# Expert slot loop: row gather prefetch distance raised from three slots to four, with the pool, tensor and vector engine semaphore counts adjusted

A Trainium2 kernel in raw Bass, reviewed for correctness before it was run.

## The reference

~~~python
import numpy as np
import jax
import jax.numpy as jnp
def _softmax(x, axis=-1):
    return jax.nn.softmax(x, axis=axis)
def _gelu(x):
    return jax.nn.gelu(x, approximate=True)
def _silu(x):
    return jax.nn.silu(x)
def _sigmoid(x):
    return jax.nn.sigmoid(x)
def _layernorm(x, axis=-1, eps=1e-05):
    m = jnp.mean(x, axis=axis, keepdims=True)
    v = jnp.var(x, axis=axis, keepdims=True)
    return (x - m) / jnp.sqrt(v + eps)
def _scatter_add(tgt, idx, src, axis=0):
    return tgt.at[idx].add(src)
def _segment_sum(src, seg, n):
    return jax.ops.segment_sum(src, seg, n)
kernel_name = 'mk_adj_ffn_d2_adj_r2_b4b8c9'
def setup_inputs(seed: int=0):
    np.random.seed(seed)
    _w = jnp.asarray
    def _rec_inputs():
        import jax
        import jax.numpy as jnp
        _gk = jax.random.key(seed)
        x = -0.0002928 + 1 * jax.random.normal(jax.random.fold_in(_gk, 1), (4096, 256), jnp.float32)
        _w = (1.0 + jnp.arange(4096, dtype=jnp.float32)) ** (-0.5)
        _w = _w / _w.mean()
        _pij = jnp.clip(0.00195312 * _w[:, None] * _w[None, :], 0.0, 1.0)
        _a = jax.random.uniform(jax.random.fold_in(_gk, 2), (4096, 4096)) < _pij
        _a = jnp.logical_or(_a, jnp.eye(4096, dtype=bool))
        _af = _a.astype(jnp.float32)
        adj = _af
        return (x, adj)
    x, adj = _rec_inputs()
    def _L0_gnn_setup():
        import jax, jax.numpy as jnp
        import numpy as np
        N = 4096
        F_IN = 256
        F_OUT = 256
        DENSITY = 0.01
        key = jax.random.key(seed)
        k_x, k_adj, k_w, k_b = jax.random.split(key, 4)
        input_features = jax.random.normal(k_x, (N, F_IN), dtype=jnp.float32)
        adj = (jax.random.uniform(k_adj, (N, N)) < DENSITY).astype(jnp.float32)
        idx = jnp.arange(N)
        adj = adj.at[idx, idx].set(1.0)
        W = jax.random.normal(k_w, (F_IN, F_OUT), dtype=jnp.float32) / np.sqrt(F_IN)
        b = jax.random.normal(k_b, (F_OUT,), dtype=jnp.float32) * 0.01
        return {'input_features': input_features, 'adj': adj, 'W': W, 'b': b}
    _L0_gnn_all = _L0_gnn_setup()
    _L0_gnn_in = {k: v for k, v in _L0_gnn_all.items() if k in ('W', 'b')}
    del _L0_gnn_all
    def _L0_ffn_setup():
        import jax, jax.numpy as jnp
        import numpy as np
        D_MODEL, D_FF, N_EXPERTS, TOP_K = (256, 1024, 8, 2)
        key = jax.random.key(seed)
        ks = jax.random.split(key, 7)
        B, S = (2, 1024)
        x = jax.random.normal(ks[0], (B, S, D_MODEL), dtype=jnp.float32)
        s1 = 1.0 / np.sqrt(D_MODEL)
        s2 = 1.0 / np.sqrt(D_FF)
        Wg = jax.random.normal(ks[1], (D_MODEL, N_EXPERTS), dtype=jnp.float32) * s1
        bg = jnp.zeros((N_EXPERTS,), dtype=jnp.float32)
        W1 = jax.random.normal(ks[2], (N_EXPERTS, D_MODEL, D_FF), dtype=jnp.float32) * s1
        b1 = jax.random.normal(ks[3], (N_EXPERTS, D_FF), dtype=jnp.float32) * s1
        W2 = jax.random.normal(ks[4], (N_EXPERTS, D_FF, D_MODEL), dtype=jnp.float32) * s2
        b2 = jax.random.normal(ks[5], (N_EXPERTS, D_MODEL), dtype=jnp.float32) * s2
        return {'x': x, 'Wg': Wg, 'bg': bg, 'W1': W1, 'b1': b1, 'W2': W2, 'b2': b2}
    _L0_ffn_all = _L0_ffn_setup()
    _L0_ffn_in = {k: v for k, v in _L0_ffn_all.items() if k in ('Wg', 'bg', 'W1', 'b1', 'W2', 'b2')}
    del _L0_ffn_all
    def _L1_gnn_setup():
        import jax, jax.numpy as jnp
        import numpy as np
        AVG_DEG = 32
        key = jax.random.key(seed)
        k1, k2, k3 = jax.random.split(key, 3)
        N, D_IN, D_OUT = (4096, 256, 256)
        x = jax.random.normal(k1, (N, D_IN), dtype=jnp.float32)
        u = jax.random.uniform(k2, (N, N), dtype=jnp.float32)
        A = (u < AVG_DEG / (2.0 * N)).astype(jnp.float32)
        A = A + A.T
        A = jnp.clip(A, 0.0, 1.0) * (1.0 - jnp.eye(N, dtype=jnp.float32))
        W = jax.random.normal(k3, (D_OUT, D_IN), dtype=jnp.float32) * (1.0 / np.sqrt(D_IN))
        b = jnp.zeros((D_OUT,), dtype=jnp.float32)
        return {'x': x, 'A': A, 'W': W, 'b': b}
    _L1_gnn_all = _L1_gnn_setup()
    _L1_gnn_in = {k: v for k, v in _L1_gnn_all.items() if k in ('W', 'b')}
    del _L1_gnn_all
    def _L1_ffn_setup():
        import jax, jax.numpy as jnp
        import numpy as np
        MARK_AX = 0
        OPCODE_BASE = 16
        OP_SHL = OPCODE_BASE + 23
        OP_SHR = OPCODE_BASE + 24
        ALU_LO = 64
        ALU_HI = 80
        AX_CARRY_LO = 96
        OUTPUT_LO = 128
        OUTPUT_HI = 144
        B, SEQ, D = (8, 16384, 256)
        key = jax.random.key(seed)
        ks = jax.random.split(key, 6)
        x = jax.random.uniform(ks[0], (B, SEQ, D), dtype=jnp.float32) * 0.4
        mark = (jax.random.uniform(ks[1], (B, SEQ)) < 0.75).astype(jnp.float32)
        op_sel = jax.random.randint(ks[2], (B, SEQ), 0, 3)
        lo = jax.random.randint(ks[3], (B, SEQ), 0, 16)
        hi = jax.random.randint(ks[4], (B, SEQ), 0, 16)
        sa = jax.random.randint(ks[5], (B, SEQ), 0, 16)
        oh = lambda idx: jax.nn.one_hot(idx, 16, dtype=jnp.float32)
        x = x.at[..., MARK_AX].set(mark)
        x = x.at[..., OP_SHL].set((op_sel == 1).astype(jnp.float32))
        x = x.at[..., OP_SHR].set((op_sel == 2).astype(jnp.float32))
        x = x.at[..., ALU_LO:ALU_LO + 16].set(oh(lo))
        x = x.at[..., ALU_HI:ALU_HI + 16].set(oh(hi))
        x = x.at[..., AX_CARRY_LO:AX_CARRY_LO + 16].set(oh(sa))
        return {'x_bd': x}
    _L1_ffn_all = _L1_ffn_setup()
    _L1_ffn_in = {k: v for k, v in _L1_ffn_all.items() if k in ()}
    del _L1_ffn_all
    return {'x': x, 'adj': adj, 'L0_gnn_W': _L0_gnn_in['W'], 'L0_gnn_b': _L0_gnn_in['b'], 'L0_ffn_Wg': _L0_ffn_in['Wg'], 'L0_ffn_bg': _L0_ffn_in['bg'], 'L0_ffn_W1': _L0_ffn_in['W1'], 'L0_ffn_b1': _L0_ffn_in['b1'], 'L0_ffn_W2': _L0_ffn_in['W2'], 'L0_ffn_b2': _L0_ffn_in['b2'], 'L1_gnn_W': _L1_gnn_in['W'], 'L1_gnn_b': _L1_gnn_in['b']}
def reference(x, adj, L0_gnn_W, L0_gnn_b, L0_ffn_Wg, L0_ffn_bg, L0_ffn_W1, L0_ffn_b1, L0_ffn_W2, L0_ffn_b2, L1_gnn_W, L1_gnn_b):
    import jax
    import jax.numpy as jnp
    def _L0_gnn_ref(input_features, adj, W, b):
        import jax, jax.numpy as jnp
        import numpy as np
        N = 4096
        F_IN = 256
        F_OUT = 256
        DENSITY = 0.01
        A = (adj != 0).astype(input_features.dtype)
        hidden = input_features @ W + b
        deg = jnp.sum(A, axis=0)
        return A @ hidden / deg[:, None]
    def _L0_ffn_ref(x, Wg, bg, W1, b1, W2, b2):
        import jax, jax.numpy as jnp
        import numpy as np
        D_MODEL, D_FF, N_EXPERTS, TOP_K = (256, 1024, 8, 2)
        B, S, D = x.shape
        xt = x.reshape(B * S, D)
        gate_logits = xt @ Wg + bg
        gate_scores = jax.nn.softmax(gate_logits, axis=-1)
        topk_scores, topk_idx = jax.lax.top_k(gate_scores, TOP_K)
        topk_scores = topk_scores / jnp.sum(topk_scores, axis=-1, keepdims=True)
        combine = jnp.sum(jax.nn.one_hot(topk_idx, N_EXPERTS, dtype=xt.dtype) * topk_scores[..., None], axis=1)
        h = jax.nn.gelu(jnp.einsum('td,edf->etf', xt, W1) + b1[:, None, :], approximate=False)
        expert_out = jnp.einsum('etf,efd->etd', h, W2) + b2[:, None, :]
        out = jnp.einsum('te,etd->td', combine, expert_out)
        return out.reshape(B, S, D)
    def _L1_gnn_ref(x, A, W, b):
        import jax, jax.numpy as jnp
        import numpy as np
        AVG_DEG = 32
        N = A.shape[0]
        A_t = A + jnp.eye(N, dtype=A.dtype)
        deg = jnp.sum(A_t, axis=1)
        d_inv_sqrt = jnp.where(deg > 0, jax.lax.rsqrt(deg), 0.0)
        adj_norm = A_t * d_inv_sqrt[:, None] * d_inv_sqrt[None, :]
        h = adj_norm @ x
        out = h @ W.T + b
        return jax.nn.relu(out)
    def _L1_ffn_ref(x_bd):
        import jax, jax.numpy as jnp
        import numpy as np
        MARK_AX = 0
        OPCODE_BASE = 16
        OP_SHL = OPCODE_BASE + 23
        OP_SHR = OPCODE_BASE + 24
        ALU_LO = 64
        ALU_HI = 80
        AX_CARRY_LO = 96
        OUTPUT_LO = 128
        OUTPUT_HI = 144
        B, SEQ, D = (8, 16384, 256)
        hot = x_bd > 0.5
        first16 = lambda off: jnp.argmax(hot[..., off:off + 16], axis=-1).astype(jnp.int32)
        lo = first16(ALU_LO)
        hi = first16(ALU_HI)
        sa = first16(AX_CARRY_LO)
        val = lo + 16 * hi
        shl = jnp.left_shift(val, sa) & 255
        shr = jnp.right_shift(val, sa)
        mark = hot[..., MARK_AX]
        is_shl = hot[..., OP_SHL]
        is_shr = jnp.logical_and(hot[..., OP_SHR], jnp.logical_not(is_shl))
        act_shl = jnp.logical_and(mark, is_shl)
        act_shr = jnp.logical_and(mark, is_shr)
        active = jnp.logical_or(act_shl, act_shr)
        res = jnp.where(act_shl, shl, jnp.where(act_shr, shr, 0))
        res = jnp.clip(res, 0, 255)
        rlo = res & 15
        rhi = res >> 4
        amp = 2.0 * active.astype(x_bd.dtype)
        add_lo = amp[..., None] * jax.nn.one_hot(rlo, 16, dtype=x_bd.dtype)
        add_hi = amp[..., None] * jax.nn.one_hot(rhi, 16, dtype=x_bd.dtype)
        out = x_bd.at[..., OUTPUT_LO:OUTPUT_LO + 16].add(add_lo)
        out = out.at[..., OUTPUT_HI:OUTPUT_HI + 16].add(add_hi)
        return out
    x = x + _L0_gnn_ref(_layernorm(x, axis=-1), adj, L0_gnn_W, L0_gnn_b)
    x = x + _L0_ffn_ref(_layernorm(x, axis=-1)[None], L0_ffn_Wg, L0_ffn_bg, L0_ffn_W1, L0_ffn_b1, L0_ffn_W2, L0_ffn_b2)[0]
    x = x + _L1_gnn_ref(_layernorm(x, axis=-1), adj, L1_gnn_W, L1_gnn_b)
    x = x + _L1_ffn_ref(_layernorm(x, axis=-1)[None])[0]
    return x
_drawn_inputs = setup_inputs
def setup_inputs(seed=0):
    import zlib
    import numpy as np
    out = dict(_drawn_inputs(seed))
    spreads = {'L0_ffn_bg': (0.0, 0.1), 'L1_gnn_b': (0.0, 0.1)}
    factors = {}
    for name, (base, spread) in spreads.items():
        noise = np.random.default_rng([zlib.crc32(name.encode()), seed]).standard_normal(out[name].shape)
        drawn = base * np.exp(spread * noise) if base else spread * noise
        out[name] = jnp.asarray(drawn.astype(out[name].dtype))
    for name, factor in factors.items():
        out[name] = (out[name] * factor).astype(out[name].dtype)
    return out
~~~

## The kernel before

This version passed the check below.

Parts that the change does not touch are left out, as marked.

~~~python
import concourse.bass as bass
from concourse import mybir
P = 128
T = 4096
NT = T // P
D = 256
DC = D // P
F = 1024
FC = F // P
E = 8
G = 8
NG = NT // G
SWEEP = 1024
NS = T // SWEEP
OT = SWEEP // P
RING = 8
NJG = NT // RING
RING2 = 16
EARLY = 4
HALF_SWEEP = 512
IB = SWEEP // HALF_SWEEP
SLOT = 256
SR = SLOT // P
MAX_SLOTS = (2 * T + E * (SLOT - 1)) // SLOT
MAX_PAIRS = (MAX_SLOTS + 1) // 2
BLOCKS = 2 * MAX_PAIRS * SR
WS = 64.0
YS = 256.0
EPS = 1e-5
# ... lines 30 to 33 left out
ALU = mybir.AluOpType
ACT = mybir.ActivationFunctionType
AX = mybir.AxisListType.X
ds = bass.ds
UNITS = 2 * E * DC
W2_UNIT0 = E * DC
LATE_UNIT0 = 28
LATE_ROWS_UNIT = 24
MIDDLE_RING = 4
LAST_SLOT = 2 * MAX_PAIRS
ROW = D + E
HOTS = 4
XN_RING = 8
FLAG = 1.875
SUM_SCALE = 0.25
# ... lines 49 to 61 left out
def program(nc, x, adjT, W0, b0, Wg, bg, W1, b1t, W2, b2, WL, bL, identity, upper, out):
    ln_rows = nc.dram_tensor("ln_rows", [T + P, ROW], F32, kind="Internal").ap()
    x_rows = nc.dram_tensor("x_rows", [T + P, D], F32, kind="Internal").ap()
    end = nc.sbuf_usable_end - 32
    bottom = -(-nc.sbuf_base // 64) * 64
    X_AT = (end - NT * D * 4) // 64 * 64
    W_AT = X_AT + NT * D * 4 - UNITS * 2 * 1024 * 2
    size = {F32: 4, F16: 2, I32: 4, I16: 2}
    class Region:
        def __init__(self, at, top):
            self.at, self.top = at, top
        def __call__(self, name, shape, dt):
# ... lines 74 to 77 left out
            self.at += -(-n // 64) * 64
            assert self.at <= self.top, (name, self.at, self.top)
            return t
    keep = Region(bottom, W_AT)
# ... lines 82 to 115 left out
    dinv = keep("dinv", [P, NT], F32)
    tokens = keep("tokens", [P, BLOCKS + 4 * SR], I32)
    gates = keep("gates", [P, BLOCKS], F32)
    shift1 = gates[:, 0:NT]
# ... lines 120 to 131 left out
    WORK_AT = keep.at
# ... lines 133 to 137 left out
    AFTER_AGG = work.at
    HALF_UNIT = 512
# ... lines 140 to 144 left out
    LATE_AT = W_AT - 16384
    adj_early = [Region(LATE_AT + k * 4096, W_AT)(f"adj_early{k}", [P, SWEEP], F32) for k in range(EARLY)]
    W2_u = W2.rearrange("e (h f p) d -> (e h) p f d", p=P, f=FC // 2)
    pb = [nc.alloc_psum_tensor(f"bank{i}", [P, 512], F32) for i in range(8)]
    sems = {}
    def sem(name):
        if name not in sems:
            sems[name] = nc.alloc_semaphore(name)
# ... lines 153 to 178 left out
    SUM_AT = w.at
# ... lines 180 to 182 left out
    SUMS_END = w.at
# ... lines 184 to 186 left out
    SHARED_AT = w.at
# ... lines 188 to 204 left out
    blk_hot = [w(f"blk_hot{i}", [P, HOTS, BLOCKS], F16) for i in range(2)]
    chosen16 = [w(f"chosen16{k}", [P, NT, E], F16) for k in range(2)]
    mix = w("mix", [P, NT, E], F32)
    running = w("running", [P, NT + 1, E], F32)
    best = [w(f"best{k}", [P, NT], F32) for k in range(2)]
    nearest = w("nearest", [P, NT], F32)
    end_at = w("end_at", [P, E], F32)
    base = w("base", [P, E], F32)
    lack = running[:, :, :].rearrange("p n e -> p (n e)")[:, 0:BLOCKS]
    one = w("one", [P, NT], F32)
    gap = w("gap", [P, NT], F32)
    gap_exp = w("gap_exp", [P, NT], F32)
    blk = w("blk", [P, 2, NT], F32)
    row = w("row", [P, 2, NT], F32)
    logit, key, score = (pb[i][:, 0:NT * E].rearrange("p (n e) -> p n e", e=E) for i in (3, 4, 5))
    count_ps = pb[6][:, 0:P]
    past = pb[6][:, P:P + 2 * MAX_PAIRS * E].rearrange("p (s e) -> p s e", e=E)
    lack_ps = pb[5][:, 0:BLOCKS]
    same_blk = [pb[k][:, 0:HOTS * BLOCKS].rearrange("p (q b) -> p q b", b=BLOCKS) for k in (4, 3)]
    inside = pb[0][:, 0:NT * E].rearrange("p (n e) -> p n e", e=E)
    total = pb[1][:, 0:NT * E].rearrange("p (n e) -> p n e", e=E)
    small = iter(range(0, 512, NT))
    gap_top = pb[7][:, (at := next(small)):at + NT]
    share = [pb[7][:, (at := next(small)):at + NT] for k in range(3)]
    place_f = [pb[7][:, (at := next(small)):at + NT] for k in range(2)]
    place_i = [pb[7][:, (at := next(small)):at + NT].bitcast(I32) for k in range(2)]
    blk_i = [pb[7][:, (at := next(small)):at + NT].bitcast(I32) for k in range(2)]
    need_i = pb[7][:, (at := next(small)):at + E].bitcast(I32)
    need = pb[7][:, (at := next(small)):at + E]
    slots_f = pb[7][:, (at := next(small)):at + 2 * MAX_PAIRS]
    w1_v = w1_flat.rearrange("p (h a t) f -> p a t h f", h=2, t=2)
    weights = [(ident[:, :], identity),
               (w_f[:, 0, :, :], W0.rearrange("(c p) n -> p c n", p=P)),
               (w_f[:, 1, :, :], WL.rearrange("(c p) n -> p c n", p=P)),
               (w0_end[:, :], W0[D - 1:D, :].partition_broadcast(P)),
               (wg_sb[:, :, :], Wg.rearrange("(c p) n -> p c n", p=P)),
               (wg_end[:, :], Wg[D - 1:D, :].partition_broadcast(P))]
    consts = [(before[:, :], upper),
              (bL_all[:, :], bL.rearrange("(a n) -> a n", a=1).partition_broadcast(P)),
              (bg_all[:, :], bg.rearrange("(a n) -> a n", a=1).partition_broadcast(P)),
              (b1_sb[:, :], b1t)]
    x_v = x.rearrange("(n p) d -> p n d", p=P)
    adj_v = adjT.rearrange("(j p) i -> j p i", p=P)
    W1_unit = W1.rearrange("e (c p) f -> (e c) p f", p=P)
    mine = lambda s: pb[4 * (s % 2):4 * (s % 2) + 4]
    other = lambda s: pb[4 * ((s + 1) % 2):4 * ((s + 1) % 2) + 4]
    late = other(NS - 1) + mine(NS - 1)
    LAST = D - 1
    BIG = 3.0e38
    UNIT_AT = {}
    for s, at in ((0, range(5, 30, 8)), (1, range(4, 30, 5)), (2, range(4, 30, 5))):
        for j in at:
            UNIT_AT[s, j] = len(UNIT_AT)
    assert len(UNIT_AT) == W2_UNIT0 and NS == 4 and RING == G
    def unit_out(u, h):
        return w1_v[:, u, h, :, :]
    def unit_in(t):
        return unit_f[t][:, :].rearrange("p (h f) -> p h f", h=2)
    def middle_stage(u):
        return stage[(u - W2_UNIT0) % MIDDLE_RING]
    def place(n):
        return rows_early[:, n % 4, :] if n < NT // 2 else rows_late[:, n - NT // 2, :]
    def out_row(n, first_tile, tiles, table):
        return table[n * P:(n + tiles) * P, :].rearrange("(n p) d -> p n d", p=P)
    def over_tiles(ap):
        return ap.unsqueeze(1).broadcast_to([P, NT, E])
    def over_experts(ap):
        return ap.unsqueeze(2).broadcast_to([P, NT, E])
    AHEAD = 3
    w = Region(WORK_AT, LATE_AT)
    rows = w("rows", [P, SR, ROW], F32)
    rows_end = w.at
    warm_row = Region(WORK_AT + 8192, LATE_AT)("warm_row", [P, D], F32)
    first_tokens = keep("first_tokens", [P, AHEAD * SR], I32)
    def gather(pool, indices, at):
        for r in range(SR):
            pool.indirect_dma_start(rows[:, r, :], None, ln_rows[:, :],
                                    bass.IndirectOffsetOnAxis(ap=indices[:, at + r:at + r + 1], axis=0)
                                    ).then_inc(sem("rows_loaded"), 16)
    XT_FROM, XT_EACH, ROWS_OUT_AT, ROWS_OUT_LAST = 20, 3, 4, 20
    PIECES = ((0, 2), (2, 6), (8, 8), (16, 8), (24, 8))
    with nc.Block() as block:
        @block.sync
        def _(sp):
            def load_unit(u):
                sp.wait_ge(sem("unit_lo"), u + 1)
                sp.dma_start(unit_f[u % 2][:, :], W1_unit[u]).then_inc(sem(f"unit_loaded{u % 2}"), 16)
            for s in range(NS):
                for j in range(NT):
                    sp.wait_ge(sem("adj_used"), s * NT + j + 1)
                    sp.wait_ge(sem("deg_ready"), s * NT + j + 1)
                    sp.dma_start(adj_f[j % RING][:, :], adj_v[j, :, s * SWEEP:(s + 1) * SWEEP]).then_inc(sem(f"adj_full{j % RING}"), 16)
                    if (s, j) == (0, 3):
                        for dst, src in weights:
                            sp.dma_start(dst, src).then_inc(sem("weights_loaded"), 16)
                    if (s, j) in UNIT_AT:
                        load_unit(UNIT_AT[s, j])
                if s == 0:
                    for dst, src in consts:
                        sp.dma_start(dst, src).then_inc(sem("consts_loaded"), 16)
            def store_x1(g):
                sp.wait_ge(sem("x1_ready"), (g + 1) * G)
                sp.dma_start(x_rows[g * G * P:(g + 1) * G * P, :].rearrange("(n p) d -> p n d", p=P), agg[:, g * G:(g + 1) * G, :]
                             ).then_inc(sem("x1_stored"), 16)
            def store_rows(g):
                sp.wait_ge(sem("rows_lo_ready"), (g + 1) * G)
                k = g * G - NT // 2
                sp.dma_start(ln_rows[g * G * P:(g + 1) * G * P, 0:D].rearrange("(n p) d -> p n d", p=P), rows_late[:, k:k + G, :].bitcast(F32)
                             ).then_inc(sem("late_stored"), 16)
            def load_middle_unit(u):
                k = u - W2_UNIT0
                if k >= MIDDLE_RING:
                    sp.wait_ge(sem("middle_lo"), k - MIDDLE_RING + 1)
                sp.dma_start(middle_stage(u)[:, :].rearrange("p (f d) -> p f d", d=D), W2_u[k]
                             ).then_inc(sem(f"middle_loaded{k % MIDDLE_RING}"), 16)
            for k in range(4):
                sp.wait_ge(sem("adj_used"), 3 * NT + 29 + k + RING)
                sp.wait_ge(sem("deg_ready"), 3 * NT + 29 + k + RING)
                load_middle_unit(W2_UNIT0 + k)
            for g in range(2):
                store_x1(g)
            for k in range(4, 6):
                load_middle_unit(W2_UNIT0 + k)
            store_x1(2)
            for k in range(6, 8):
                load_middle_unit(W2_UNIT0 + k)
            store_rows(2)
            store_x1(3)
            for k in range(8, 10):
                load_middle_unit(W2_UNIT0 + k)
            store_rows(3)
            for k in range(2):
                sp.wait_ge(sem(f"early_stored{k}"), 16 * (NT // 8))
            for k in range(UNITS - LATE_UNIT0):
                sp.dma_start(late_stage[k][:, :].rearrange("p (f d) -> p f d", d=D), W2_u[LATE_UNIT0 - W2_UNIT0 + k]
                             ).then_inc(sem("late_loaded"), 16)
            for u in range(W2_UNIT0 + 10, LATE_UNIT0):
# ... lines 342 to 349 left out
        def _(pool):
# ... lines 351 to 363 left out
            def split_row(n):
                pool.wait_ge(sem("hid_hi_ready"), n + 1)
                pool.tensor_tensor(feat0[:, n, 1, 0:LAST], xn_ring[:, n % XN_RING, 0:LAST], feat0[:, n, 0, 0:LAST], ALU.subtract
                                   ).then_inc(sem("hid_lo_ready"), 1)
            pool.sem_inc(sem("hid_lo_ready"), 2)
            for n in range(NT):
                split_row(n)
# ... lines 371 to 424 left out
            pool.wait_ge(sem("tokens_ready"), 1)
            pool.tensor_copy(first_tokens[:, :], tokens[:, 0:AHEAD * SR]).then_inc(sem("token_ready"), 1)
            pool.wait_ge(sem("token_ready"), 1)
            gather(pool, first_tokens, 0)
            pool.wait_ge(sem("warmed"), 16)
        @block.vector
        def _(v):
            v.sem_inc(sem("unit_lo"), 2)
            v.sem_inc(sem("agg_taken"), 4)
            st = Steps(v, sem("v_norm0"))
            var, r, t1, t2, root = norm0
# ... lines 436 to 619 left out
            for k in range(G + 1):
                if k % 4 == 0 and k < G:
                    degrees(2 * G + k, 4)
                if k < G:
# ... lines 624 to 693 left out
            BATCHES = 2 * NT // HOTS
# ... lines 695 to 716 left out
            st.did(v.scalar_tensor_tensor(out=tokens[:, 0:BLOCKS], in0=found, scalar=float(T // 2), in1=lack,
                                          op0=ALU.add, op1=ALU.add))
            st.did(v.tensor_scalar(tokens[:, BLOCKS:BLOCKS + 4 * SR], spare[:, 0:1].broadcast_to([P, 4 * SR]), float(T // 2), None, ALU.add))
            st.wait()
            v.sem_inc(sem("tokens_ready"), 1)
            st.link(v.tensor_copy(slots_f, slots_i[:, :]))
            st.link(v.tensor_tensor(past, slots_f.unsqueeze(2).broadcast_to([P, 2 * MAX_PAIRS, E]),
# ... lines 724 to 730 left out
        def _(a):
            for g, (at, tiles) in enumerate(PIECES):
                a.dma_start(agg[:, at:at + tiles, :], x_v[:, at:at + tiles, :]).then_inc(sem(f"x_loaded{g}"), 16)
            a.sem_inc(sem("deg_ready"), RING)
            def row_roots(g):
                at, tiles = PIECES[g]
# ... lines 737 to 841 left out
        def _(pe):
            pe.sem_inc(sem("adj_used"), RING)
            def tile_sums(s, j):
                pe.wait_ge(sem(f"adj_full{j % RING}"), (s * (NT // RING) + j // RING) * 16 + 16)
                if s == 0:
                    pe.wait_ge(sem("hid_lo_ready"), j + 1 + 2)
                for h in range(2):
                    for c in range(DC):
                        for ib in range(IB):
                            last = pe.matmul(mine(s)[ib * DC + c][:, :], feat0[:, j, h, c * P:(c + 1) * P],
                                             adj_0[j % RING][:, ib * HALF_SWEEP:(ib + 1) * HALF_SWEEP],
                                             start=(j == 0 and h == 0), stop=(j == NT - 1 and h == 1))
                last.then_inc(sem("adj_used"), 1)
            def rows_out(n, bank):
# ... lines 856 to 920 left out
                        n = (s - 1) * OT + j - at
                        if j == at:
                            pe.wait_ge(sem("w_lo_ready"), 2)
                            pe.wait_ge(sem("pick_set"), 1)
                            pe.wait_ge(sem("sum_lo_ready"), s * 4)
                        if s < NS - 1:
                            pe.wait_ge(sem("agg_taken"), n + 1)
                        elif n >= 2 * OT + 4:
                            pe.wait_ge(sem("x1_ready"), n - 4 + 1)
                        rows_out(n, other(s)[n % OT % 4])
            pe.wait_ge(sem("x1_ready"), (NS - 1) * OT)
            for k in range(OT):
                pe.wait_ge(sem("sum_lo_ready"), (NS - 1) * 4 + k // 4 * DC + DC)
                rows_out((NS - 1) * OT + k, late[k])
            pe.wait_ge(sem("choice_ready"), 1)
            pe.wait_ge(sem("x1_ready"), NT)
            pe.wait_ge(sem("tail_taken"), OT)
            chosen = [chosen16[k][:, :, :].rearrange("p n e -> p (n e)") for k in range(2)]
            pe.matmul(pb[0][:, 0:NT * E], before16[:, :], chosen[0], start=True, stop=False)
            pe.matmul(pb[1][:, 0:NT * E], ones16[:, :], chosen[0], start=True, stop=False)
            pe.wait_ge(sem("choice_ready"), 2)
            pe.matmul(pb[0][:, 0:NT * E], before16[:, :], chosen[1], start=False, stop=True)
            pe.matmul(pb[1][:, 0:NT * E], ones16[:, :], chosen[1], start=False, stop=True).then_inc(sem("ranks_ready"), 1)
            for q in range(2 * NT):
                if q % HOTS == 0:
                    pe.wait_ge(sem("hot_ready"), q // HOTS * 2 + 2)
                i, m = q // HOTS % 2, q % HOTS
                pe.matmul(pb[2][:, 0:BLOCKS], row_hot[i][:, m, :], blk_hot[i][:, m, :], start=(q == 0), stop=(q == 2 * NT - 1)
                          ).then_inc(sem("inverse_used"), 1)
    w = Region(WORK_AT, LATE_AT)
    w.at = rows_end
    warm = w("warm", [P, G], F32)
    rT = w("rT", [P, 2, DC, SLOT], F16)
    act_f = [w(f"act_f{i}", [P, 2, SLOT], F32) for i in range(4)]
    act_h = w("act_h", [P, 2, FC, SLOT], F16)
    y = w("y", [P, SR, D], F32)
    FQ = FC // 2
    token = w("token", [P, (AHEAD + 1) * SR], I32)
    y_f = w("y_f", [P, SR, D], F32)
    b2_all = w("b2_all", [P, E, D], F32)
    UH = 1024 // D
    with nc.Block() as block:
        @block.sync
        def _(sp):
            sp.dma_start(b2_all[:, :, :].rearrange("p e n -> p (e n)"), b2.rearrange("(a e) n -> a (e n)", a=1).partition_broadcast(P)
                         ).then_inc(sem("b2_loaded"), 16)
            sp.wait_ge(sem("w2_parts"), UNITS - W2_UNIT0)
            for j in range(EARLY):
                sp.dma_start(adj_early[j][:, :], adj_v[j, :, 0:SWEEP]).then_inc(sem(f"adj_g_full{j}"), 16)
        @block.gpsimd
        def _(pool):
            pool.sem_inc(sem("y_free"), 1)
            def add_rows(r):
                pool.indirect_dma_start(x_rows[:, :], bass.IndirectOffsetOnAxis(ap=token[:, r:r + 1], axis=0),
                                        y[:, r, :], None, compute_op=ALU.add).then_inc(sem("landed"), 16)
            def landed_until(s, r):
                pool.wait_ge(sem("landed"), (s * SR + r) * 16 + 16)
                pool.sem_inc(sem("waited"), 1)
            def rows_free(s):
                pool.wait_ge(sem("rT_ps_ready"), s + 1)
                pool.wait_ge(sem("gates_taken"), s + 1)
                pool.sem_inc(sem("waited"), 1)
            def take_tokens(s):
                pool.tensor_copy(token[:, :], tokens[:, ds(s * SR, (AHEAD + 1) * SR)]).then_inc(sem("token_ready"), 1)
                pool.wait_ge(sem("token_ready"), s + 1 + 1)
            def scaled(s):
                pool.wait_ge(sem("y_scaled"), (s + 2) * SR)
                pool.sem_inc(sem("waited"), 1)
            assert SR == 2 and AHEAD == 3
            last = pool.value_load(table[0:1, LAST_SLOT:LAST_SLOT + 1], min_val=2 * T // SLOT - 1, max_val=MAX_SLOTS - 1)
            for s in range(2):
                pool.wait_ge(sem("rows_loaded"), (s + 1) * 16 * SR)
                rows_free(s)
                gather(pool, first_tokens, (s + 1) * SR)
            take_tokens(0)
            with pool.Fori(0, last) as s:
                scaled(s)
                add_rows(0)
                rows_free(s + 2)
                gather(pool, token, AHEAD * SR)
                landed_until(s, 0)
                add_rows(1)
                pool.wait_ge(sem("rows_loaded"), (s + 4) * (16 * SR))
                landed_until(s, 1)
                pool.sem_inc(sem("y_free"), 1)
                take_tokens(s + 1)
            scaled(last)
            for r in range(SR):
                add_rows(r)
                landed_until(last, r)
            pool.sem_inc(sem("slots_done"), 1)
        @block.tensor
        def _(pe):
            last_slot = pe.value_load(table[0:1, LAST_SLOT:LAST_SLOT + 1], min_val=2 * T // SLOT - 1, max_val=MAX_SLOTS - 1)
            def transposes(s):
                pe.wait_ge(sem("rows_loaded"), (s + 1) * (16 * SR))
                dst = pb[0][:, :].bitcast(F16).rearrange("p (h c n) -> p h c n", h=2, c=DC)
                for h in range(2):
                    for c in range(DC):
                        for r in range(SR):
                            last = pe.transpose(dst[:, h, c, r * P:(r + 1) * P],
                                                rows[:, r, 0:D].bitcast(F16)[:, h * D + c * P:h * D + (c + 1) * P], ident16[:, :])
                last.then_inc(sem("rT_ps_ready"), 1)
            def expert_of(s):
                return pe.value_load(table[0:1, ds(s, 1)], min_val=0, max_val=E - 1)
            def first_layer(s, e, q):
                pe.wait_ge(sem("act_f_ready"), s * FQ + q + 1)
                for k in range(2):
                    f = 2 * q + k
                    m = 0
                    for c in range(DC):
                        for wh, xh in ((0, 0), (0, 1), (1, 0)):
                            last = pe.matmul(pb[2 + q][:, k * SLOT:(k + 1) * SLOT],
                                             w1_part(e * DC + (f // FQ * W2_UNIT0 + c), wh)[:, (f % FQ) * P:(f % FQ + 1) * P],
                                             rT[:, xh, c, :], start=(m == 0), stop=(m == 5))
                            m += 1
                last.then_inc(sem("act_ps_ready"), 1)
            def second_layer(s, e, q):
                pe.wait_ge(sem("act_h_ready"), s * FQ + q + 1 + FQ)
                for k in range(2):
                    f = 2 * q + k
                    for ah, wh in ((0, 0), (0, 1), (1, 0)):
                        for r in range(SR):
                            last = pe.matmul(pb[6 + r][:, 0:D], act_h[:, ah, f, r * P:(r + 1) * P],
                                             experts[:, ds(e * DC + (W2_UNIT0 + f // UH), 1), wh,
                                                     (f % UH) * D:(f % UH + 1) * D].rearrange("p a n -> p (a n)"),
                                             start=(f == 0 and (ah, wh) == (0, 0)), stop=(f == FC - 1 and ah == 1))
                last.then_inc(sem("act_h_used"), 1)
            def second_layer_may_begin(s, e):
                pe.wait_ge(sem("y_taken"), s + 1)
                pe.wait_ge(sem("w2_parts"), e * 2 + 2)
            pe.sem_inc(sem("act_h_used"), FQ)
            transposes(0)
            e = expert_of(0)
            pe.wait_ge(sem("rT_ready"), 1)
            for q in range(FQ):
                first_layer(0, e, q)
            transposes(1)
            with pe.Fori(0, last_slot) as s:
                e = expert_of(s + 1)
                e2 = expert_of(s)
                pe.wait_ge(sem("rT_ready"), s + 2)
                for q in range(FQ):
                    first_layer(s + 1, e, q)
                transposes(s + 2)
                second_layer_may_begin(s, e2)
                for q in range(FQ):
                    second_layer(s, e2, q)
            e2 = expert_of(last_slot)
            second_layer_may_begin(last_slot, e2)
            for q in range(FQ):
                second_layer(last_slot, e2, q)
        @block.scalar
        def _(a):
            a.sem_inc(sem("act_f_ready"), FQ)
            a.wait_ge(sem("cnt_ready"), 1)
            a.activation(root[:, :], root_in[:, :], ACT.Sqrt).then_inc(sem("cnt_root"), 1)
            a.activation(warm[:, :], std[:, :], ACT.Gelu)
            last_slot = a.value_load(table[0:1, LAST_SLOT:LAST_SLOT + 1], min_val=2 * T // SLOT - 1, max_val=MAX_SLOTS - 1)
            with a.Fori(0, last_slot + 1) as s:
                e = a.value_load(table[0:1, ds(s, 1)], min_val=0, max_val=E - 1)
                for q in range(FQ):
                    a.wait_ge(sem("act_ps_ready"), s * FQ + q + 1)
                    a.wait_ge(sem("act_h_ready"), s * FQ + q + 1)
                    for k in range(2):
                        last = a.activation(act_f[q][:, k, :], pb[2 + q][:, k * SLOT:(k + 1) * SLOT], ACT.Gelu,
                                            bias=b1_sb[:, ds(e * FC + (2 * q + k), 1)], scale=1.0 / WS)
                    last.then_inc(sem("act_f_ready"), 1)
            a.activation(root_warm[:, :], std[:, 0:1], ACT.Sqrt)
        @block.vector
        def _(v):
            v.sem_inc(sem("act_h_ready"), FQ)
            v.sem_inc(sem("y_taken"), 1)
            v.sem_inc(sem("y_scaled"), SR)
            def split_hidden(s, q):
                v.wait_ge(sem("act_f_ready"), s * FQ + q + 1 + FQ)
                v.wait_ge(sem("act_h_used"), s * FQ + q + 1)
                hi = act_h[:, 0, 2 * q:2 * q + 2, :]
                v.tensor_copy(hi, act_f[q][:, :, :]).then_inc(sem("act_hi_ready"), 1)
                v.wait_ge(sem("act_hi_ready"), s * FQ + q + 1)
                v.tensor_tensor(act_h[:, 1, 2 * q:2 * q + 2, :], act_f[q][:, :, :], hi, ALU.subtract
                                ).then_inc(sem("act_h_ready"), 1)
            def next_rows(s):
                e = v.value_load(table[0:1, ds(s, 1)], min_val=0, max_val=E - 1)
                v.wait_ge(sem("rT_ps_ready"), s + 1)
                v.tensor_copy(rT[:, :, :, :].rearrange("p h c n -> p (h c n)"), pb[0][:, :].bitcast(F16)).then_inc(sem("rT_ready"), 1)
                v.tensor_copy(gates[:, ds(s * SR, SR)], rows[:, :, ds(D + e, 1)].rearrange("p r a -> p (r a)")
                              ).then_inc(sem("gates_taken"), 1)
            def split_late(k):
                v.wait_ge(sem("late_hi"), k + 1)
                v.scalar_tensor_tensor(out=experts[:, LATE_UNIT0 + k, 1, :], in0=late_stage[k][:, :], scalar=WS,
                                       in1=experts[:, LATE_UNIT0 + k, 0, :], op0=ALU.mult, op1=ALU.subtract
                                       ).then_inc(sem("w2_parts"), 1)
            def take_y(s):
                e = v.value_load(table[0:1, ds(s, 1)], min_val=0, max_val=E - 1)
                v.wait_ge(sem("act_h_used"), (s + 2) * FQ)
                v.wait_ge(sem("y_scaled"), s * SR + SR)
                for r in range(SR):
                    last = v.scalar_tensor_tensor(out=y_f[:, r, :], in0=pb[6 + r][:, 0:D], scalar=1.0 / WS,
                                                  in1=b2_all[:, ds(e, 1), :].rearrange("p a d -> p (a d)"),
                                                  op0=ALU.mult, op1=ALU.add)
                last.then_inc(sem("y_taken"), 1)
            def scale_y(s):
                v.wait_ge(sem("y_taken"), s + 2)
                v.wait_ge(sem("gates_taken"), s + 1)
                v.wait_ge(sem("y_free"), s + 1)
                for r in range(SR):
                    v.tensor_scalar(y[:, r, :], y_f[:, r, :], gates[:, ds(s * SR + r, 1)], None, ALU.mult
                                    ).then_inc(sem("y_scaled"), 1)
            st = Steps(v, sem("v_root"))
            def count_inputs():
                st.link(v.tensor_scalar(cnt[:, :], tail[:, :, 0], 1.0 / (FLAG * SUM_SCALE), 1.0, ALU.mult, ALU.add))
                v.tensor_scalar(root_in[:, :], cnt[:, :], 1e-30, None, ALU.max).then_inc(sem("cnt_ready"), 1)
            def count_roots():
                v.wait_ge(sem("cnt_root"), 1)
                st.link(v.reciprocal(dinv[:, :], root[:, :]))
                st.link(v.tensor_tensor(square[:, :], dinv[:, :], dinv[:, :], ALU.mult))
                st.link(v.tensor_tensor(root[:, :], square[:, :], root_in[:, :], ALU.mult))
                st.link(v.tensor_scalar(square[:, :], root[:, :], -0.5, 1.5, ALU.mult, ALU.add))
                st.link(v.tensor_tensor(root[:, :], square[:, :], dinv[:, :], ALU.mult))
                st.link(v.scalar_tensor_tensor(out=dinv[:, :], in0=cnt[:, :], scalar=0.0, in1=root[:, :],
                                               op0=ALU.is_gt, op1=ALU.mult))
                st.did(v.tensor_scalar(dinv_y[:, :], dinv[:, :], 1.0 / (YS * FLAG * SUM2_SCALE * WS), None, ALU.mult))
                st.did(v.tensor_scalar(grow[:, :], ident[:, :], 254.0, 1.0, ALU.mult, ALU.add))
                st.link(v.tensor_copy(step16[:, :], step16_i[:, :]))
                for k in range(3):
                    st.did(v.tensor_scalar(rank[:, k * 16:(k + 1) * 16], step16[:, :], -1.0, 16.0, ALU.mult, ALU.add))
            v.sem_inc(sem("w2_parts"), LATE_UNIT0 - W2_UNIT0)
            last_slot = v.value_load(table[0:1, LAST_SLOT:LAST_SLOT + 1], min_val=2 * T // SLOT - 1, max_val=MAX_SLOTS - 1)
            count_inputs()
            next_rows(0)
            count_roots()
            for k in range(2):
                split_late(k)
            for q in range(FQ - 1):
                split_hidden(0, q)
            next_rows(1)
            split_hidden(0, FQ - 1)
            for k in range(2, UNITS - LATE_UNIT0):
                split_late(k)
            v.wait_ge(sem("b2_loaded"), 16)
            with v.Fori(0, last_slot) as s:
                next_rows(s + 2)
                for q in range(FQ):
                    split_hidden(s + 1, q)
                take_y(s)
                scale_y(s)
            take_y(last_slot)
            scale_y(last_slot)
    w = Region(WORK_AT, LATE_AT)
    feat = w("feat", [P, NT, 2, D], F16)
    agg_hi = w("agg_hi", [P, DC, SWEEP], F16)
    agg_lo = w("agg_lo", [P, DC, SWEEP], F16)
    w = Region(W_AT, X_AT)
    adj_g = adj_early + [w(f"adj_g{b}", [P, SWEEP], F32) for b in range(EARLY, RING2)]
    adj_1 = [flags_of(adj_g[b][:, :]) for b in range(RING2)]
    scale = w("scale", [P, G], F32)
    scaled = w("scaled", [P, 2, D], F32)
    proj = w("proj", [P, 2, D], F32)
    made = [w(f"made{i}", [P, G, D], F32) for i in range(2)]
    factor = w("factor", [P, G], F32)
    shift = w("shift", [P, G], F32)
    LOOKED = 112
    z = w("z", [P, G, LOOKED], F32)
    hot = w("hot", [P, G, 3 * 16], F32)
    top = w("top", [P, G, 3], F32)
    idx = w("idx", [P, G, 3], F32)
    idx_i = w("idx_i", [P, G, 3], I32)
    val = w("val", [P, G], F32)
    val_i = w("val_i", [P, G], I32)
    sh_i = w("sh_i", [P, 2, G], I32)
    sh_f = w("sh_f", [P, 2, G], F32)
    flag = w("flag", [P, G, 3], F32)
    act2 = w("act2", [P, 2, G], F32)
    res = w("res", [P, G], F32)
    res_i = w("res_i", [P, G], I32)
    nib_i = w("nib_i", [P, G, 2], I32)
    nib = w("nib", [P, G, 2], F32)
    add32 = w("add32", [P, G, 2, 16], F32)
    out_v = out.rearrange("(n p) d -> p n d", p=P)
    x2_v = x_rows[0:T, :].rearrange("(n p) d -> p n d", p=P)
    MARK, OP_SHL, OP_SHR, ALU_LO, OUTPUT_LO = 0, 39, 40, 64, 128
    assert ALU_LO + 48 == LOOKED
    GROUPS = ((0, 8), (8, 8), (16, 8), (24, 4), (28, 4))
    LAST_GROUP = len(GROUPS) - 1
    assert sum(tiles for _, tiles in GROUPS) == NT
    ROWS_FROM = 3
    last_banks = [pb[k] for k in (2, 3, 6, 7)]
    def halves(s):
        return GROUPS[s][1] * P // HALF_SWEEP
    def sums_before(s):
        return sum(halves(i) * DC for i in range(s))
    def slot_of(s, j):
        return (s * NT + j) % RING2
    def loads_of(s, j):
        return ((s * NT + j) // RING2 + 1) * 16
    def own(s, j):
        return GROUPS[s][0] <= j < GROUPS[s][0] + GROUPS[s][1]
    def bank_of(s, k):
        return last_banks[k] if s == LAST_GROUP else other(s + 1)[k % 4]
    with nc.Block() as block:
        @block.sync
        def _(sp):
            def load_x2(g):
                at, tiles = PIECES[g]
                sp.dma_start(x_sb[:, at:at + tiles, :], x2_v[:, at:at + tiles, :]).then_inc(sem(f"x_loaded{g}"), 16)
            def load_tile(s, j):
                at, tiles = GROUPS[s]
                sp.wait_ge(sem("adj_g_used"), s * NT + j + 1)
                sp.dma_start(adj_g[slot_of(s, j)][:, 0:tiles * P], adj_v[j, :, at * P:(at + tiles) * P]
                             ).then_inc(sem(f"adj_g_full{slot_of(s, j)}"), 16)
            load_x2(0)
            for g in range(1, len(PIECES)):
                load_x2(g)
                if g < 4:
                    for j in range(g * 4, g * 4 + 4):
# ... lines 1237 to 1245 left out
        def _(pool):
# ... lines 1247 to 1253 left out
            def store(s):
                at, tiles = GROUPS[s]
                pool.wait_ge(sem("out_ready"), s + 1)
                pool.dma_start(out_v[:, at:at + tiles, :], made[s % 2][:, 0:tiles, :]).then_inc(sem(f"out_stored{s % 2}"), 16)
            pool.sem_inc(sem("feat_ready"), 2)
            for n in range(NT):
                if own(0, n):
# ... lines 1261 to 1272 left out
        def _(v):
            v.sem_inc(sem("proj_ready"), 4)
            v.sem_inc(sem("x3_ready"), 2)
            def factors(st, tiles, tag, turn):
                part = slice(0, tiles)
# ... lines 1278 to 1408 left out
        def _(pe):
            pe.sem_inc(sem("adj_g_used"), RING2)
            def tile_sums(s, j):
                b = slot_of(s, j)
# ... lines 1413 to 1417 left out
                for h in range(2):
                    for c in range(DC):
                        for ib in range(halves(s)):
                            last = pe.matmul(mine(s)[ib * DC + c][:, :], feat[:, j, h, c * P:(c + 1) * P],
                                             adj_1[b][:, ib * HALF_SWEEP:(ib + 1) * HALF_SWEEP],
                                             start=(j == 0 and h == 0), stop=(j == NT - 1 and h == 1))
                last.then_inc(sem("adj_g_used"), 1)
            def rows_out(s, k):
                project(pe, bank_of(s, k)[:, 0:D], agg_hi, agg_lo, slice(k * P, (k + 1) * P), wLs, D).then_inc(sem("proj_ps_ready"), 1)
            for s in range(len(GROUPS)):
                if s >= 2:
                    pe.wait_ge(sem("proj_ready"), GROUPS[s - 1][0] + 4)
                for j in range(NT):
                    tile_sums(s, j)
                    k = j - ROWS_FROM
                    if s and 0 <= k < GROUPS[s - 1][1]:
                        if k == 0:
                            pe.wait_ge(sem("agg_lo_ready"), sums_before(s))
# ... lines 1436 to 1442 left out
def kernel(x, adj, L0_gnn_W, L0_gnn_b, L0_ffn_Wg, L0_ffn_bg, L0_ffn_W1, L0_ffn_b1, L0_ffn_W2, L0_ffn_b2, L1_gnn_W, L1_gnn_b):
# ... lines 1444 to 1460 left out
    args = [nc.dram_tensor(k, a.shape, mybir.dt.from_np(a.dtype), kind="ExternalInput").ap() for k, a in arrays.items()]
    out = nc.dram_tensor("out", (T, D), F32, kind="ExternalOutput").ap()
# ... lines 1463 to 1466 left out
~~~

## The change

The change issues each slot's indirect row gather one pool trip earlier. The gather is then already queued when the single `rows` buffer becomes free, instead of waiting for an earlier slot's scaled output. The prologue gathers slots 1 to 3, and trip `s` gathers slot `s + 4` using a token window one slot wider. One extra increment of `rT_ps_ready` and one of `gates_taken` after the tensor and vector loops release the pool's final prefetch, whose rows nobody consumes.

~~~diff
--- before.py
+++ after.py
@@ -269,9 +269,9 @@
     def over_tiles(ap):
         return ap.unsqueeze(1).broadcast_to([P, NT, E])
     def over_experts(ap):
         return ap.unsqueeze(2).broadcast_to([P, NT, E])
-    AHEAD = 3
+    AHEAD = 4
     w = Region(WORK_AT, LATE_AT)
     rows = w("rows", [P, SR, ROW], F32)
     rows_end = w.at
     warm_row = Region(WORK_AT + 8192, LATE_AT)("warm_row", [P, D], F32)
@@ -985,23 +985,23 @@
                 pool.wait_ge(sem("token_ready"), s + 1 + 1)
             def scaled(s):
                 pool.wait_ge(sem("y_scaled"), (s + 2) * SR)
                 pool.sem_inc(sem("waited"), 1)
-            assert SR == 2 and AHEAD == 3
+            assert SR == 2 and AHEAD == 4
             last = pool.value_load(table[0:1, LAST_SLOT:LAST_SLOT + 1], min_val=2 * T // SLOT - 1, max_val=MAX_SLOTS - 1)
-            for s in range(2):
+            for s in range(AHEAD - 1):
                 pool.wait_ge(sem("rows_loaded"), (s + 1) * 16 * SR)
                 rows_free(s)
                 gather(pool, first_tokens, (s + 1) * SR)
             take_tokens(0)
             with pool.Fori(0, last) as s:
                 scaled(s)
                 add_rows(0)
-                rows_free(s + 2)
+                rows_free(s + 3)
                 gather(pool, token, AHEAD * SR)
                 landed_until(s, 0)
                 add_rows(1)
-                pool.wait_ge(sem("rows_loaded"), (s + 4) * (16 * SR))
+                pool.wait_ge(sem("rows_loaded"), (s + 5) * (16 * SR))
                 landed_until(s, 1)
                 pool.sem_inc(sem("y_free"), 1)
                 take_tokens(s + 1)
             scaled(last)
@@ -1065,8 +1065,9 @@
                 transposes(s + 2)
                 second_layer_may_begin(s, e2)
                 for q in range(FQ):
                     second_layer(s, e2, q)
+            pe.sem_inc(sem("rT_ps_ready"), 1)
             e2 = expert_of(last_slot)
             second_layer_may_begin(last_slot, e2)
             for q in range(FQ):
                 second_layer(last_slot, e2, q)
@@ -1164,8 +1165,9 @@
                 for q in range(FQ):
                     split_hidden(s + 1, q)
                 take_y(s)
                 scale_y(s)
+            v.sem_inc(sem("gates_taken"), 1)
             take_y(last_slot)
             scale_y(last_slot)
     w = Region(WORK_AT, LATE_AT)
     feat = w("feat", [P, NT, 2, D], F16)
~~~

## The check

The check is the build for the chip, then a run in the instruction-level simulator with its race detector on. The run must end, and the outputs must be finite and agree with the reference within bounds. The ways it can end:

A. it passes
B. a data race: two accesses to the same memory (SBUF, PSUM or DRAM) that nothing orders, a PSUM bank conflict among them
C. a semaphore race: a wait that different increments can meet, or an increment or clear that is not ordered with a wait and can change what the wait sees
D. deadlock or hang: instructions wait on each other for ever, whether the build finds the cycle, the simulator stops, or the run times out
E. NaN or inf turns up in an output or on the way
F. wrong values: finite, but they differ from the reference by more than the check allows
G. a read of memory that was never written or still holds another tile's data, or an access out of bounds
H. the build refuses the kernel: no space, an operand or instruction that the hardware rules do not allow, or a check of the builder such as low-precision accumulation
I. the chip stops the program with an error

## The review, before the run

Write L for the last slot, with 31 <= L <= 38.

**Space and indices.** `first_tokens` grows from 24 to 32 bytes and `token` from 32 to 40. Both still round to 64, so no later tile moves. `MAX_SLOTS` is 39 and `BLOCKS` is 80, so `tokens` has 88 columns. `take_tokens(L)` ends at 2·38+10 = 86, and a conservative bound of 39 ends at 88. Columns 80 to 87 are written by the `tokens[:, BLOCKS:BLOCKS + 4 * SR]` instruction. Safe.

**Which slot is gathered.** The prologue uses `first_tokens` columns 2, 4 and 6, giving slots 1, 2 and 3. In trip s, `token` holds slots s to s+4, so offset `AHEAD * SR` = 8 is slot s+4. `add_rows` still uses columns 0 and 1, which are slot s. Safe.

**`rows_loaded`.** After trip s, slots 0 to s+4 have been gathered, so the count is (s+5)·32, matching the new wait. That wait precedes `take_tokens(s + 1)`, so `token` is not overwritten under a gather in flight. It also orders the last two gathers, whose rows PE never reads.

**Reuse of `rows`.** The gather of slot s+4 needs `rT_ps_ready` >= s+4 and `gates_taken` >= s+4. These mean that the transposes and the gate copy of slot s+3 are done. Both happen in trip s+1 of their engines.

**Deadlock.** Pool trip s now waits for PE and vector trip s+1.
- PE needs slot s+3's rows, gathered in pool trip s-1 or in the prologue.
- Vector's `next_rows(s+3)` comes before `scale_y(s+1)`, the first wait that needs pool trip s to end.
- The prologue's third gather needs `transposes(2)` and `next_rows(2)`, which need only slot 2's rows.

No cycle.

**Final counts.** Pool trip L-1 waits for L+3 on both semaphores. Transposes and gate copies cover slots 0 to L+1, which is L+2 increments. The two added increments supply the last one, so the run can end.

**Vector's extra increment.** Between the gate copy of slot L+1 and `v.sem_inc(sem("gates_taken"), 1)`, Vector waits on its own later instructions (`act_hi_ready` in `split_hidden`, `y_taken` in `scale_y`). In-order completion therefore places the copy first. Safe.

**PE's extra increment deserves the least trust.** The transpose increments are attached to the last transpose: `last.then_inc(sem("rT_ps_ready"), 1)`. The new `pe.sem_inc(sem("rT_ps_ready"), 1)` is a separate instruction. The Trainium skill's PSUM page says a sequencer increment follows the dispatch of earlier matmuls, not their completion. The question is whether anything proves `transposes(L+1)` complete before it.

Take L = 31. PE trip 30 issues `transposes(32)`, then these waits:
- `y_taken` >= 31, met by `take_y(29)` in vector trip 29.
- `w2_parts`, which is unrelated to the transposes.
- `act_h_ready` >= 30·4+q+1+4 = 125+q, met by `split_hidden(30, q)`, also in vector trip 29.

Vector trip 29 depends only on `transposes(31)`. No PE wait covers `transposes(32)`, and PE never waits on its own output here.

The 33rd count can therefore come from `transposes(32)` or from the loose increment. Two waits ask for 33: `next_rows(32)` on Vector, which reads `pb[0]`, and `rows_free(32)` on Pool in trip 29, which guards `rows`. Neither must finish before PE reaches the loose increment. In likely timing, 48 second-layer matmuls hide this, so values would be right, but the ordering is not established.

The existing code is careful here. Initial credits such as `pe.sem_inc(sem("act_h_used"), FQ)` precede the engine's increments, and `v.sem_inc(sem("tokens_ready"), 1)` follows `st.wait()`. Attaching the extra increment to a later matmul, or waiting for the transposes on PE first, would close it.

**Numerics.** The arithmetic and the order of accumulation are unchanged.

The main doubt is whether the detector treats a same-engine `sem_inc` as ordered after earlier matmuls.

A 0.38, B 0.05, C 0.48, D 0.04, E 0.00, F 0.02, G 0.02, H 0.01, I 0.00

Forecast: C

## The result

The version failed with a semaphore race.

~~~text
SemaphoreRace: DVE (I-5911) waits for semaphore $200 rT_ps_ready >= 38, which can be met by PE (I-5324) (incremented it to 38) and also by PE (I-5493) (incremented it to 39): on hardware the wait may pass after either.
~~~

## The repair

A later version passed the same check. Against the failing version:

~~~diff
--- before.py
+++ after.py
@@ -1060,18 +1060,20 @@
                 e = expert_of(s + 1)
                 e2 = expert_of(s)
                 pe.wait_ge(sem("rT_ready"), s + 2)
                 for q in range(FQ):
                     first_layer(s + 1, e, q)
                 transposes(s + 2)
                 second_layer_may_begin(s, e2)
                 for q in range(FQ):
                     second_layer(s, e2, q)
+            pe.wait_ge(sem("rT_ready"), last_slot + 2)
+            pe.wait_ge(sem("rows_loaded"), (last_slot + 3) * (16 * SR))
             pe.sem_inc(sem("rT_ps_ready"), 1)
             e2 = expert_of(last_slot)
             second_layer_may_begin(last_slot, e2)
             for q in range(FQ):
                 second_layer(last_slot, e2, q)
         @block.scalar
         def _(a):
             a.sem_inc(sem("act_f_ready"), FQ)
             a.wait_ge(sem("cnt_ready"), 1)
@@ -1160,18 +1162,19 @@
             for k in range(2, UNITS - LATE_UNIT0):
                 split_late(k)
             v.wait_ge(sem("b2_loaded"), 16)
             with v.Fori(0, last_slot) as s:
                 next_rows(s + 2)
                 for q in range(FQ):
                     split_hidden(s + 1, q)
                 take_y(s)
                 scale_y(s)
+            v.wait_ge(sem("rT_ps_ready"), last_slot + 3)
             v.sem_inc(sem("gates_taken"), 1)
             take_y(last_slot)
             scale_y(last_slot)
     w = Region(WORK_AT, LATE_AT)
     feat = w("feat", [P, NT, 2, D], F16)
     agg_hi = w("agg_hi", [P, DC, SWEEP], F16)
     agg_lo = w("agg_lo", [P, DC, SWEEP], F16)
     w = Region(W_AT, X_AT)
     adj_g = adj_early + [w(f"adj_g{b}", [P, SWEEP], F32) for b in range(EARLY, RING2)]
~~~

## Which parts matter

Each of these was run through the same check:

- only the part of the repair at lines 1069 to 1069 (from `pe.sem_inc(sem("rT_ps_ready"), 1)`) of the failing version: passed the check
- only the part of the repair at lines 1169 to 1169 (from `v.sem_inc(sem("gates_taken"), 1)`) of the failing version: failed with a semaphore race, as before

## Why

**Counts.** `rT_ps_ready` is raised by one per call of `transposes`, through `last.then_inc(sem("rT_ps_ready"), 1)`. Slots 0 to L+1 give L+2 increments, where L is `last_slot`. The change adds one more after the loop: `pe.sem_inc(sem("rT_ps_ready"), 1)`.

The message names increments to 38 and 39. If 39 is the loose one, then L+3 = 39 and L = 36, within the bounds 31 to 38. The increment to 38 is then `transposes(37)`, issued in PE trip 35. The DVE wait for 38 is `next_rows(37)`, in vector trip 35, through `v.wait_ge(sem("rT_ps_ready"), s + 1)`.

The other reading, that 39 comes from a further `transposes` call, is closed by the code. The next trip would begin with `pe.wait_ge(sem("rT_ready"), s + 2)` at s = 36, which needs 38. That count comes from `next_rows(37)` itself, after its wait has passed.

**The missing order.** Inside the loop that same `rT_ready` wait keeps each increment behind the DVE wait for the previous one. After the last trip it does not occur again. Between `transposes(37)` and the loose increment PE waits for three things:

- `y_taken` >= 36, reached by `take_y(34)`.
- `w2_parts`, which is unrelated.
- `act_h_ready` >= 35·4+q+1+4, reached by `split_hidden(35, q)`.

Both vector steps belong to vector trip 34, before `next_rows(37)`. Nothing holds the loose increment until DVE has passed its wait, or until the transposes have completed. Pool has the same exposure: `rows_free(s + 3)` at s = 34 also asks for 38. The message reports only the DVE wait.

That the looseness matters is suggested by the version that passed. PE raises `act_h_used` there for q = 0 to 3 without waiting in between for DVE to pass its wait for the value before (the `act_h_ready` waits in `second_layer` are met by an earlier `split_hidden` of the same slot), while `split_hidden` waits for each single value. Those increments are attached to matmuls.

**The repair.** The part at the PE increment passed alone, so it is the cure. `pe.wait_ge(sem("rT_ready"), last_slot + 2)` asks for 38, so `next_rows(37)` has passed its wait and copied `pb[0]`. The transposes are then complete as well.

`pe.wait_ge(sem("rows_loaded"), (last_slot + 3) * (16 * SR))` asks for the rows of slot 38. That gather is issued in pool trip 34, after the Pool wait for 38. Both waiters are therefore past before the count can reach 39, and only waits for 39 remain: the pool's final one and, in the full repair, the one added on Vector after its loop. This orders real events and does not merely quiet the tool.

No cycle arises. Neither new PE wait needs the loose increment. They need vector trip 35 and pool trip 34, and the waits for 39 come later: in pool trip 35 and, in the full repair, on Vector after its loop.

**What did not matter.** The vector part, `v.wait_ge(sem("rT_ps_ready"), last_slot + 3)`, failed alone with the same kind of race, and the PE part passed without it. The code already orders that increment. `scale_y(35)` waits for `y_free` >= 36, which is reached when pool trip 34 ends, after Pool's wait for `gates_taken` >= 38.

**Not settled.** The two PE waits were run only together, so whether `rT_ready` alone would satisfy the check is not run. Attaching the increment to a later matmul is also not run.

## On a chip

A real hazard in principle: the Trainium skill's PSUM page says a sequencer increment can fire while earlier matmuls are still in flight, so DVE could read `pb[0]` under the transposes (a bank collision) or overwrite `rT` while `first_layer` of the last slot still reads it. By the code, slot L+1's own transposed rows are never used, and 48 second-layer matmuls stand between the transposes and the increment, so visible harm looks unlikely. No chip run is shown.

## The review in hindsight

The forecast was right, for the right reason. The deciding step was to list every PE wait after the last transposes, set `w2_parts` aside and place the others in vector trip L-2, ending in "No PE wait covers `transposes(32)`". With L = 31 it named two waits for 33, on DVE and on Pool. With L = 36 those are the waits for 38, and the DVE one is in the message.

One argument was right and can be made stronger. For `gates_taken` the review called the vector increment safe because in-order completion "places the copy first". That orders the two increments. It means that the loose increment cannot stand in for the copy's. The code also shows that Pool's wait for the earlier value has passed, which the review did not claim: the line is `v.wait_ge(sem("y_free"), s + 1)` in `scale_y`, with counts. The conclusion held, and the runs of parts agree.

The review also left 0.38 on a pass, because it was unsure how the detector treats a same-engine `sem_inc`. It could have noted that `pe.wait_ge(sem("rT_ready"), s + 2)` separates successive increments in every trip and is absent after the last one.

## What to carry to other kernels

When a loop's prefetch distance grows and a standalone `sem_inc` makes up the missing count after the loop, find every wait for the previous value, on every engine, and show that each has passed before the extra increment, or that the extra increment is ordered after all the increments that the wait counts. The waits at the head of the loop body often give that order trip by trip and are gone after the last trip. A standalone increment does not by itself prove that earlier matmuls of its engine have completed, as the Trainium skill's PSUM page states, so put it behind a wait on the consumer's progress, or behind a wait for those matmuls or an explicit drain.
